# A change to a kernel

A Trainium2 kernel in Tile. Each change is traced through the code before it is run; then its result is given, and at the end why.

## The inputs

The reference program's inputs, by name, type and shape:

~~~text
x: float32 [8, 128, 512]
itok_B_2_6: int32 [8]
itok_B_3_7: int32 [8]
itok_Bx16_0_63: int32 [8, 16]
itok_B_207_1644: int32 [8]
itok_B_0_7: int32 [8]
L0_cond_W_gate: float32 [1376, 512]
L0_cond_W_up: float32 [1376, 512]
L0_cond_W_down: float32 [512, 1376]
L0_cond_A_gate: float32 [1, 16, 16, 512]
L0_cond_B_gate: float32 [1, 16, 1376, 16]
L0_cond_A_up: float32 [1, 16, 16, 512]
L0_cond_B_up: float32 [1, 16, 1376, 16]
L0_cond_A_down: float32 [1, 16, 16, 1376]
L0_cond_B_down: float32 [1, 16, 512, 16]
L0_ffn_base_W: float32 [512, 512]
L0_ffn_router_W: float32 [8, 512]
L0_ffn_lora_A: float32 [8, 512, 16]
L0_ffn_lora_B: float32 [8, 16, 512]
L1_cond_A: float32 [8, 512, 16]
L1_cond_B: float32 [8, 16, 512]
L1_ffn_A: float32 [8, 16, 512]
L1_ffn_B: float32 [8, 512, 16]
L1_ffn_Wr: float32 [8, 512]
L1_ffn_br: float32 [8]
L2_cond_Wq: float32 [4096, 512]
L2_cond_Wk: float32 [1024, 512]
L2_cond_Wv: float32 [1024, 512]
L2_cond_Wo: float32 [512, 4096]
L2_cond_q_norm_w: float32 [128]
L2_cond_k_norm_w: float32 [128]
L2_cond_k_cache: float32 [64, 32, 8, 128]
L2_cond_v_cache: float32 [64, 32, 8, 128]
L2_ffn_W: float32 [512, 512]
L2_ffn_b: float32 [512]
L2_ffn_A: float32 [512, 32]
L2_ffn_Bmat: float32 [32, 512]
L2_ffn_LiMEs: float32 [8, 32]
L3_cond_W: float32 [512, 512]
L3_cond_Wr: float32 [8, 512]
L3_cond_A: float32 [8, 16, 512]
L3_cond_B: float32 [8, 512, 16]
L3_ffn_A_w: float32 [512, 512]
L3_ffn_B_w: float32 [512, 512]
L3_ffn_Wq_w: float32 [16, 512]
L3_ffn_keys: float32 [64, 16]
~~~

## The kernel

This version passes the check below. Parts that the changes do not touch are left out, as marked.

~~~python
import itertools
import math
from contextlib import ExitStack
from types import SimpleNamespace
import concourse.bass as bass
import concourse.tile as tile
from concourse import bass_isa, mybir
from concourse._compat import with_exitstack
F32 = mybir.dt.float32
I32 = mybir.dt.int32
AF = mybir.ActivationFunctionType
ALU = mybir.AluOpType
AX = mybir.AxisListType
PSUM = bass.MemoryType.PSUM
P = 128
NB = 8
NT = NB * P
D = 512
DC = D // P
TG = NT // 512
FF = 1376
NF = (FF + P - 1) // P
HQ, HK, HD = 32, 8, 128
L = 512
LK = L + P
NQ = 8
GK = HK // NQ
REP = HQ // HK
# ... lines 29 to 40 left out
def forward(ctx: ExitStack, tc: tile.TileContext, a: dict, out: bass.AP):
    nc = tc.nc
    pe, act, dve, pool, sp = nc.tensor, nc.scalar, nc.vector, nc.gpsimd, nc.sync
    def mm(o, lhsT, rhs, start, stop):
        pe.matmul(o, lhsT, rhs, start=start, stop=stop)
    const = ctx.enter_context(tc.tile_pool(name="const", bufs=1))
# ... lines 47 to 52 left out
    rp = c1.enter_context(tc.tile_pool(name="rp", bufs=1, side="right"))
    x = xpool.tile([P, DC, NT], F32, tag="x", name="x")
    w3T, wB3T, A2T = (
        nc.dram_tensor(n, shape, F32, kind="Internal").ap()
        for n, shape in (("w3_turned", (D, D)), ("wB3_turned", (D, P)), ("A2_turned", (32, D)))
    )
    late_weights = [
        (a["base3"][d * P : (d + 1) * P, :], w3T[:, d * P : (d + 1) * P].rearrange("(b i) (q j) -> q i b j", i=32, j=32))
        for d in range(DC)
    ]
    late_weights.append((a["wB3"], wB3T.rearrange("(b i) (q j) -> q i b j", i=32, j=32)))
    late_weights.append((
        a["A2"].rearrange("(c p) r -> p c r", p=P), A2T.rearrange("i (c q j) -> q i c j", q=4, j=32)
# ... lines 66 to 73 stand in the diff
    cg = ExitStack()
    st = cg.enter_context(tc.tile_pool(name="st", bufs=2))
    def gate_weights(f, by=sp, parts=(slice(0, DC),)):
        fw = min(P, FF - f * P)
        fs = slice(f * P, f * P + fw)
        ws = [st.tile([P, DC, P], F32, tag="w" + n, name=f"w{n}_{f}") for n in "gu"]
        for cs in parts:
            for n, w in zip("gu", ws):
                by.dma_start(w[:, cs, :fw], a[f"W{n}T"].rearrange("(c p) o -> p c o", p=P)[:, cs, fs])
        return ws
    ids0_i = const.tile([P, NB], I32, tag="lora_ids_i", name="lora_ids_i")
    for c in range(DC):
        for t in (slice(0, 256), slice(256, 512)) if c == 0 else (slice(0, 512),):
            sp.dma_start(x[:, c, t], a["xT"][c * P : (c + 1) * P, t])
        if c == 0:
            first = gate_weights(0, act, (slice(0, 1), slice(1, 2), slice(2, DC)))
        if c == 1:
            sp.dma_start(ids0_i, a["lora_ids"].partition_broadcast(P))
    sp.dma_start(x[:, :, 512:NT], a["xT"].rearrange("(c p) t -> p c t", p=P)[:, :, 512:NT])
    second = gate_weights(1)
    eps = const.tile([P, 1], F32, tag="eps", name="eps")
    pool.memset(eps, EPS_RMS)
    nought = w0.tile([P, NT // 4], F32, tag="tdm", name="nought")
    dve.memset(nought, 0.0)
    ramp = w0.tile([P, P], F32, tag="ramp", name="ramp")
    p_div32 = const.tile([P, 1], F32, tag="p_div32", name="p_div32")
# ... lines 100 to 106 left out
    within32 = w0.tile([P, 32], F32, tag="within32", name="within32")
    dve.transpose(within32, ramp[:, 0:32])
    p_mod32 = within32[:, 0:1]
    def of_partition(name, l, scalar, op, r=None):
        t = const.tile([P, 1], F32, tag=name, name=name)
# ... lines 112 to 117 left out
    p_mod16 = of_partition("p_mod16", upper, -16.0, ALU.mult, p_mod32)
    p_div16 = of_partition("p_div16", p_div32, 2.0, ALU.mult, upper)
    part = of_partition("part", p_div32, 32.0, ALU.mult, p_mod32)
    ident = const.tile([P, P], F32, tag="ident", name="ident")
    block16 = const.tile([P, 8], F32, tag="block16", name="block16")
    dve.tensor_scalar(block16, eight, p_div16, None, ALU.is_equal)
    def ints(name, n, where=const):
        ti = where.tile([P, n], I32, tag=name + "_i", name=name + "_i")
# ... lines 126 to 130 left out
    def rows(name, n, where=const):
# ... lines 132 to 134 left out
    ids0 = const.tile([P, NB], F32, tag="lora_ids", name="lora_ids")
    dve.tensor_copy(ids0, ids0_i)
    sel8 = const.tile([P, 8], F32, tag="sel8", name="sel8")
    dve.tensor_tensor(sel8, ids0, block16, ALU.mult)
    row0 = const.tile([P, 1], F32, tag="row0", name="row0")
    dve.tensor_reduce(row0, sel8, AX.X, ALU.add)
    dve.tensor_scalar(row0, row0, 16.0, p_mod16, ALU.mult, ALU.add)
    row0_i = const.tile([P, 1], I32, tag="row0_i", name="row0_i")
    rows_known = dve.tensor_copy(row0_i, row0)
    dve.tensor_scalar(ident, ramp, part, None, ALU.is_equal)
    half16 = const.tile([P, 8], F32, tag="half16", name="half16")
    dve.tensor_scalar(half16, block16, 0.5, None, ALU.mult)
    block32 = const.tile([P, 4], F32, tag="block32", name="block32")
    dve.tensor_scalar(block32, eight[:, 0:4], p_div32, None, ALU.is_equal)
    lower = const.tile([P, 8, 8], F32, tag="lower", name="lower")
    dve.tensor_tensor(
        lower,
        eight.unsqueeze(1).to_broadcast([P, 8, 8]),
        eight.unsqueeze(2).to_broadcast([P, 8, 8]),
        ALU.is_lt,
    )
    ids1 = ints("adapter_ids", NB)
# ... lines 157 to 163 stand in the diff
    }
# ... lines 165 to 171 stand in the diff
            lang.unsqueeze(2).to_broadcast([P, NB, 8]),
            ALU.is_equal,
        )
        yield dve.tensor_scalar(bias3, bias3, 5.0, None, ALU.mult)
        for what, order in (("v", "p (b c j) -> p b c j"), ("k", "p (b j c) -> p b c j")):
            selp = w0.tile([P, NB, 4, 4], F32, tag="selp", name="selp_" + what)
            yield dve.tensor_tensor(
                selp,
                table.rearrange(order, b=NB, c=4),
                block32.unsqueeze(1).unsqueeze(1).to_broadcast([P, NB, 4, 4]),
                ALU.mult,
            )
            page = const.tile([P, NB * 4], F32, tag="page", name="page_" + what)
            yield dve.tensor_reduce(page.rearrange("p (b c) -> p b c", c=4), selp, AX.X, ALU.add)
            yield dve.tensor_scalar(page, page, 32.0, p_mod32, ALU.mult, ALU.add)
            for qd in range(NQ):
                yield dve.tensor_scalar(kvrow[what][:, qd, :], page, float(NQ), float(qd), ALU.mult, ALU.add)
    def load_small(dst_pool, name, shape, src, tag=None, bufs=None):
        kw = {} if bufs is None else {"bufs": bufs}
        t = dst_pool.tile(shape, F32, tag=tag or name, name=name, **kw)
        sp.dma_start(t, src)
        return t
# ... lines 194 to 217 stand in the diff
            if bias is not None:
                lb = sm.tile(n8, F32, tag="lg", name=f"lg_{tag}_{g}")
                dve.tensor_tensor(lb, lg, bias[:, g * HB : (g + 1) * HB, :], ALU.add)
                lg = lb
            mx = sm.tile([P, HB], F32, tag="mx", name=f"mx_{tag}_{g}")
            dve.tensor_reduce(mx, lg, AX.X, ALU.max)
            e = sm.tile(n8, F32, tag="e", name=f"e_{tag}_{g}")
            dve.tensor_tensor(e, lg, mx.unsqueeze(2).to_broadcast(n8), ALU.subtract)
            act.activation(e, e, AF.Exp)
            if topk:
                by = lg if topk == "logits" else e
                n88 = [P, HB, 8, 8]
                me = by.unsqueeze(3).to_broadcast(n88)
                other = by.unsqueeze(2).to_broadcast(n88)
# ... lines 232 to 234 left out
                dve.tensor_tensor(r2, other, me, ALU.is_equal)
                dve.tensor_tensor(r2, r2, lower.unsqueeze(1).to_broadcast(n88), ALU.mult)
                dve.tensor_tensor(r1, r1, r2, ALU.add)
                rank = sm.tile(n8, F32, tag="rank", name=f"rank_{tag}_{g}")
                dve.tensor_reduce(rank, r1, AX.X, ALU.add)
                dve.scalar_tensor_tensor(e, rank, 2.0, e, ALU.is_lt, ALU.mult)
            s = sm.tile([P, HB], F32, tag="s", name=f"s_{tag}_{g}")
            dve.tensor_reduce(s, e, AX.X, ALU.add)
            dve.tensor_scalar(s, s, 1.0 / mult, None, ALU.mult)
            dve.reciprocal(s, s)
            dve.tensor_tensor(e, e, s.unsqueeze(2).to_broadcast(n8), ALU.mult)
            mw = sm.tile([P, HB, P], F32, tag="mw", name=f"mw_{tag}_{g}", bufs=1)
            dve.tensor_tensor(
                mw.rearrange("p i (e r) -> p i e r", r=16),
                M[g][:, :, 0:128].rearrange("p i (e r) -> p i e r", r=16),
                e.unsqueeze(3).to_broadcast([P, HB, 8, 16]),
# ... lines 251 to 253 left out
        def mix(g, bank):
            pt = bank([P, HB, P], f"midTp_{tag}_{g}")
            for i in range(HB):
                pe.transpose(pt[:, i, :], E[g][:, i, :], ident)
            T[g] = sm.tile([P, 512], F32, tag="midT", name=f"midT_{tag}_{g}")
            act.copy(T[g], pt.rearrange("p i t -> p (i t)"))
        def outs(g, os, bank):
            tok = slice(g * 512, (g + 1) * 512)
            for o in os:
                ps = bank([P, 512], f"eo_{tag}_{g}_{o}")
                if base is not None:
                    for c in range(DC):
                        mm(ps, base[:, c, o * P : (o + 1) * P], yT[:, c, tok], c == 0, False)
                mm(ps, wB[:, o * P : (o + 1) * P], T[g], base is None, True)
                evac(o, tok, ps)
# ... lines 269 to 281 stand in the diff
    wB1 = load_small(ew, "wB1", [P, D], a["wB1"], tag="wB")
    br = rows("br", 8)
    base0 = load_small(wop, "base0", [P, DC, D], chunks(a["base0"]), tag="o7")
    with c0:
        psp = c0.enter_context(tc.tile_pool(name="psp", bufs=8, space=PSUM))
        def gathered(name, n):
            t = w0.tile([P, n], F32, tag=name, name=name)
            pool.indirect_dma_start(
                out=t, out_offset=None, in_=a[name],
                in_offset=bass.IndirectOffsetOnAxis(ap=row0_i[:, 0:1], axis=0),
            )
            return t
        idle = psp.tile([P, NT // 4], F32, tag="mm", name="idle")
        for _ in range(5):
            mm(idle, nought[:, 0:P], nought, True, True)
        Ag, Au = gathered("Ag", D), gathered("Au", D)
# ... lines 298 to 303 stand in the diff
                yield dve.transpose(spare[:, cols], Ad[:, cols])
                for q in range(4):
                    kept(sp.dma_start(
# ... lines 307 to 319 stand in the diff
            k = n // P
            r = w0.tile([P, (n + P - 1) // P, P], F32, tag=tag, name=name)
            kept(sp.dma_start(r[:, 0:k, :], src[0 : k * P].rearrange("(f p) r -> p f r", p=P)))
            if n % P:
                kept(sp.dma_start(r[: n - k * P, k, :], src[k * P : n]))
            return r
        def transposed(t, n, name, tag=None):
            k = (n + P - 1) // P
            r = w0.tile([P, k, P], F32, tag=tag or name, name=name)
            for q in range(0, k, 4):
                m = min(4, k - q)
                ps = psp.tile([P, 4, P], F32, tag="mm", name=f"{name}_{q}")
# ... lines 332 to 335 left out
                act.copy(r[:, q : q + len(full), :], ps[:, 0 : len(full), :])
                if len(full) < m:
                    w = n - (q + m - 1) * P
                    act.copy(r[:w, q + m - 1, :], ps[:w, m - 1, :])
            return r
        def quarter(j):
            return slice(j * NT // 4, (j + 1) * NT // 4)
        def slot(j):
            return slice(j * 32, (j + 1) * 32)
        def mmq(o, lhsT, rhs, start, stop):
            pe.matmul(o, lhsT, rhs, start=start, stop=stop, skip_group_check=True)
        def bank(name):
            return psp.tile([P, 2, NT // 4], F32, tag="mm", name=name)
        def pair_masked(dst, ps):
            dve.tensor_tensor(
                dst.rearrange("p (i t) -> p i t", i=2),
                ps.rearrange("p (i t) -> p i t", i=2),
                half2.unsqueeze(2).to_broadcast([P, 2, P]),
                ALU.mult,
            )
        half2 = w0.tile([P, 2], F32, tag="half2", name="half2")
        dve.tensor_reduce(half2, half16.rearrange("p (j i) -> p i j", i=2), AX.X, ALU.add)
        tgm = w0.tile([P, NT // 4], F32, tag="tgm", name="tgm")
        tum = w0.tile([P, NT // 4], F32, tag="tum", name="tum")
        def lora_in():
            AT = [transposed(t, D, n) for t, n in ((Ag, "AgT"), (Au, "AuT"))]
            ps = bank("t")
            for k in range(2):
                for c in range(DC):
                    for j in range(4):
                        mmq(ps[slot(j), k, :], AT[k][:, c, slot(j)], x[:, c, quarter(j)], k == 0 and c == 0, c == DC - 1)
            pair_masked(tgm, ps[:, 0, :])
            pair_masked(tum, ps[:, 1, :])
        h = w0.tile([P, NF, NT], F32, tag="h", name="h")
        def gates(f, ws, between):
            fw = min(P, FF - f * P)
# ... lines 372 to 382 left out
        xs = ypool.tile([P, TG, 4, 2, NT // 4], F32, tag="y", name="xs0")
        def token_blocks(g):
            return [x[:, 2 * i : 2 * i + 2, quarter(2 * g + j)] for i in range(2) for j in range(2)]
        def token_sums(g):
            b11, b12, b21, b22 = token_blocks(g)
            t1, t2, t3, t4 = (xs[:, g, k] for k in range(4))
            for o, l, r in ((t1, b12, b11), (t2, b22, t1), (t3, b22, b12), (t4, b21, t2)):
                kept(dve.tensor_tensor(o, l, r, ALU.subtract))
        def weight_sums(f, ws, by=pool):
            fw = min(P, FF - f * P)
# ... lines 393 to 401 left out
        def gates_by_seven(f, A, meanwhile):
            fw = min(P, FF - f * P)
            fs = slice(f * P, f * P + fw)
# ... lines 405 to 408 left out
            def new(name, g):
                return st.tile([P, NT // 4], F32, tag=f"{name}{g}", name=f"{name}_{f}_{g}", bufs=1)[:fw]
            B = []
            for g in range(TG):
                b11, _, b21, b22 = token_blocks(g)
                t1, t2, t3, t4 = (xs[:, g, k] for k in range(4))
# ... lines 415 to 417 left out
                kept(act.copy(p1, one[:, 0]))
                into(two[:, 0], s2, t2, True)
                into(two[:, 1], s1, t1, False)
# ... lines 421 to 432 left out
            for (W, t), at in (((Bg, tgm), ((0, 0), (1, 1))), ((Bu, tum), ((2, 0), (1, 0)))):
                for g in range(TG):
                    for i, (k, h_) in enumerate(at):
                        j = 2 * g + i
                        mmq(B[g][k][:, h_], W[slot(j), fs], t[slot(j), :], False, True)
            for g, (one, two, six, p1, u, _, _, _) in enumerate(B):
# ... lines 439 to 446 left out
        def lora_gates(f, banks):
            fw = min(P, FF - f * P)
            fs = slice(f * P, f * P + fw)
            for k, (B, t) in enumerate(((Bg, tgm), (Bu, tum))):
                for j in range(4):
                    mmq(banks[j][:fw, k, :], B[slot(j), fs], t[slot(j), :], False, True)
            for j in range(4):
                sg = st.tile([P, NT // 4], F32, tag=f"g{1 + j % 2}{j // 2}", name=f"sg_{f}_{j}", bufs=1)
                act.activation(sg[:fw], banks[j][:fw, 0, :], AF.Silu)
                dve.tensor_tensor(h[:fw, f, quarter(j)], sg[:fw], banks[j][:fw, 1, :], ALU.mult)
        NH = NF // 2
        LAST = FF - (NF - 1) * P
        wd, wl = [], []
        def down_loaded():
            for k in range(2):
                os_ = slice(2 * k * P, (2 * k + 2) * P)
                t = w0.tile([P, NF, 2 * P], F32, tag=f"wd{k}", name=f"wd_{k}")
                kept(sp.dma_start(
                    t[:, 0 : NF - 1, :],
                    a["WdT"][0 : (NF - 1) * P, os_].rearrange("(f p) o -> p f o", p=P),
                ))
                kept(sp.dma_start(t[:LAST, NF - 1, :], a["WdT"][(NF - 1) * P : FF, os_]))
                kept(sp.dma_start(t[LAST:, NF - 1, :], Bd[slot(0), os_]))
                wd.append(t)
        def last_loaded():
            wl.append([wd[k][:, NF - 1, :] for k in range(2)])
            both = w0.tile([P, 2, D], F32, tag="Bu", name="wl_12")
            ends = [w0.tile([P, 2 * P], F32, tag=t, name=f"wl_3_{t}") for t in ("tgm", "tum")]
            wl.extend([[both[:, i, 2 * k * P : (2 * k + 2) * P] for k in range(2)] for i in range(2)])
            wl.append(ends)
            for t, h_ in ((both[:, 0], slice(0, D)), (both[:, 1], slice(0, D)), (ends[0], slice(0, 2 * P)), (ends[1], slice(2 * P, D))):
                kept(sp.dma_start(t[:LAST], a["WdT"][(NF - 1) * P : FF, h_]))
            for q, t, h_ in ((1, both[:, 0], slice(0, D)), (2, both[:, 1], slice(0, D)), (3, ends[0], slice(0, 2 * P)), (3, ends[1], slice(2 * P, D))):
                kept(sp.dma_start(t[LAST:], Bd[slot(q), h_]))
# ... lines 481 to 492 left out
        def h_sums(g, t, held=lambda: None):
# ... lines 494 to 496 left out
            t1, t2, t4 = (t[:, n] for n in range(3))
            for o, l, r in ((t1, b12, b11), (t2, b22, t1), (t4, b21, t2)):
                kept(dve.tensor_tensor(o, l, r, ALU.subtract))
            held((b11, b21, b22, t1, t2, b12, t4))
            kept(dve.tensor_tensor(b12, b22, b12, ALU.subtract))
        kept = tc.keep_in_program_order
        with tc.issue_after(rows_known.ins):
            for g in range(TG):
                token_sums(g)
            A = weight_sums(1, second, dve)
        banks = gates(0, first, lora_in)
        lora_gates(0, banks)
        rot, angles, turn_angles = rotary(tc, rp, w0, lens, part, rows, kept)
        tabled = tables()
        turning = turned_by_parts(h)
# ... lines 512 to 519 stand in the diff
                down_loaded()
            if f == NF // 2:
                AW = [down_weights(0, wop.tile([P, 3, NH, P], F32, tag="os", name="wds_0"))]
        cg.close()
        st = c0.enter_context(tc.tile_pool(name="st2", bufs=2, reuse_waits="tile"))
        ranks_turned.append(loaded(down_turned, FF, "AdT", "Bg"))
        last_loaded()
        w11 = const.tile([P, 136], F32, tag="w11", name="w11")
        def weights_turned():
            for n in range(0, len(late_weights), 2):
                ts = []
                for i, (src, _) in enumerate(late_weights[n : n + 2]):
                    t = w0.tile([P, 2, D], F32, tag=("Ad", "Bg")[i], name=f"late_{n + i}")
# ... lines 533 to 536 left out
                for (_, dst), (t, m) in zip(late_weights[n : n + 2], ts):
                    kept(dve.transpose(t[:, 1, :m], t[:, 0, :m]))
                    for q in range(4):
                        kept(sp.dma_start(dst[q], t[32 * q : 32 * q + 32, 1, :m].rearrange("i (b j) -> i b j", j=32)))
                yield
        def ranks_to_ranks(wb1T):
            ps = psp.tile([P, 136], F32, tag="mm", name="w11p")
            for c in range(DC):
                mm(ps, wb1T[:, c, :], wmr1[:, c, :], c == 0, c == DC - 1)
            act.copy(w11, ps)
        tdm = w0.tile([P, NT // 4], F32, tag="tdm", name="tdm")
        def lora_down(AdT):
            ps = bank("td")
            for f in range(NF):
                fw = min(P, FF - f * P)
                for j in range(4):
                    mmq(ps[slot(j), 0, :], AdT[:fw, f, slot(j)], h[:fw, f, quarter(j)], f == 0, f == NF - 1)
            pair_masked(tdm, ps[:, 0, :])
            for j in range(4):
                act.copy(h[LAST:, NF - 1, quarter(j)], tdm[slot(j), :])
        class Down:
            def __init__(self, g, k):
                self.g, self.k = g, k
                self.even, self.odd = (bank(f"dn_{g}_{k}_{j}") for j in range(2))
                self.p1, self.u = (
                    st.tile([P, NT // 4], F32, tag=n, name=f"{n}_dn_{g}_{k}") for n in ("dp", "du")
# ... lines 563 to 568 left out
            def begin(self):
                a11, b11 = AW[self.k][0], HB_[self.g][0]
                self.into(self.even[:, 0], a11, b11, True)
                kept(act.copy(self.p1, self.even[:, 0]))
            def go_on(self):
                a11, a12, a22, s1, s2, s3, s4 = AW[self.k]
                b11, b21, b22, t1, t2, t3, t4 = HB_[self.g]
                u, p1, even, odd = self.u, self.p1, self.even, self.odd
                self.into(odd[:, 1], s1, t1, True)
# ... lines 578 to 585 left out
                for (i, j), ps in self.c.items():
                    q = 2 * self.g + j
                    mmq(ps, wl[q][self.k][:, i * P : (i + 1) * P], h[:, NF - 1, quarter(q)], False, True)
            def out(self):
                for (i, j), ps in self.c.items():
                    y = y0[:, 2 * self.k + i, quarter(2 * self.g + j)]
                    if (i, j) == (0, 0):
                        act.copy(y, ps)
# ... lines 594 to 596 left out
            return psp.tile(shape, F32, tag="mm", name=name)
        HB_ = []
# ... lines 599 to 606 left out
        h_sums(0, ypool.tile([P, 3, NH, NT // 4], F32, tag="y", name="hs_0"), meanwhile)
        turning = weights_turned()
        downs[0].go_on()
        next(turning)
        downs[1].go_on()
        h_sums(1, st.tile([P, 3, NH, NT // 4], F32, tag="hs", name="hs_1", bufs=1), HB_.append)
        y0 = ypool.tile([P, DC, NT], F32, tag="y", name="y0")
# ... lines 614 to 619 left out
        next(turning)
        mids0, route0, mix0, outs0 = experts("l0", wmr0, "probs", 2.0, None, wB0, base0, y0, add_to_x)[:4]
# ... lines 622 to 625 left out
        next(turning)
# ... lines 627 to 629 left out
    psa = ExitStack()
    with psa:
        c2 = psa.enter_context(ExitStack())
        ps_ = psa.enter_context(tc.tile_pool(name="psa", bufs=2, space=PSUM, reuse_waits="tile"))
        sums = nc.dram_tensor("sums", (HQ * NB // REP, REP * P), F32, kind="Internal").ap()
        def small_bank(shape, name):
            return ps_.tile(shape, F32, tag="av", name=name)
# ... lines 637 to 655 stand in the diff
        mids0(1, small_bank)
# ... lines 657 to 672 stand in the diff
        kept = nc.dram_tensor("kept_x", (P, DC, NT), F32, kind="Internal").ap()
        c1.close()
        cl = ExitStack()
        late = cl.enter_context(tc.tile_pool(name="late", bufs=1, side="right"))
        def bank(tag, shape, name):
            return ps_.tile(shape, F32, tag=tag, name=name, bufs=2 if tag == "av" else 3)
        def room(tag, shape, name):
            return (ypool if tag == "y" else wop).tile(shape, F32, tag=tag, name=name)
        def end_of(in_order):
            return ending(
                tc, a, out, x, ident, bias3, experts, late,
                lambda shape, name: ww.tile(shape, F32, tag="q7", name=name),
                lambda shape, name: ww.tile(shape, F32, tag="qs", name=name), room, chunks, mm, late_turned, in_order,
            )
        y2, end = att.run(late, end_of, bank, lambda: sp.dma_start(kept, x))
        c2.close()
        c3 = ExitStack()
        w3 = c3.enter_context(tc.tile_pool(name="w3", bufs=1, reuse_waits="tile"))
        ex["sm"] = c3.enter_context(tc.tile_pool(name="sm3", bufs=2, side="right", reuse_waits="tile"))
        end.open3(w3, ex["sm"])
        end.layer2(y2, bank, do=range(NB - 2, NB))
    redo_i = const.tile([P, 1], I32, tag="redo_i", name="redo_i")
    def sums_checked(behind):
        odd, all_ = (w3.tile([P, HQ * NB], F32, tag=t, name=t) for t in ("odd", "all"))
        sp.dma_start(all_, sums.rearrange("n (a c) -> (n a) c", c=HQ * NB))
# ... lines 698 to 700 left out
        some = const.tile([P, 1], F32, tag="some", name="some")
        dve.tensor_reduce(some, odd, AX.X, ALU.max)
        anyone = const.tile([P, 1], F32, tag="anyone", name="anyone")
# ... lines 704 to 708 left out
        end.layer3(lambda tag, shape, name: psp.tile(shape, F32, tag="mm", name=name), sums_checked)
    cl.close()
    redo = nc.values_load(redo_i[0:1, 0:1], min_val=0, max_val=1)
    with tc.If(redo > 0):
        sp.dma_start(x, kept)
        y2 = attention_any(tc, a, x, ident, lens, kvrow, part, ww, wop, ypool, eps, rows, chunks, mm)
        with ExitStack() as c3:
            late = c3.enter_context(tc.tile_pool(name="late_a", bufs=1, side="right"))
            w3 = c3.enter_context(tc.tile_pool(name="w3_a", bufs=1))
            ex["sm"] = c3.enter_context(tc.tile_pool(name="sm3_a", bufs=2, side="right"))
            psp = c3.enter_context(tc.tile_pool(name="ps3_a", bufs=8, space=PSUM))
            def bank(tag, shape, name):
                return psp.tile(shape, F32, tag="mm", name=name)
            end = ending(
                tc, a, out, x, ident, bias3, experts, late,
                lambda shape, name: ww.tile(shape, F32, tag="q7", name=name),
                lambda shape, name: ww.tile(shape, F32, tag="qs", name=name), room, chunks, mm, late_turned,
# ... lines 726 to 734 left out
def attention(tc, a, x, ident, lens, kvrow, part, ww, wop, ypool, sums, rot, eps, psa, c2, chunks, mm):
    nc = tc.nc
    pe, act, dve, pool, sp = nc.tensor, nc.scalar, nc.vector, nc.gpsimd, nc.sync
    NC = LK // P
    NP = NB // 2
# ... lines 740 to 744 left out
    hide = ap.tile([P, NB, 4], F32, tag="hide", name="hide")
    dve.tensor_tensor(
        hide,
        kpos.unsqueeze(1).to_broadcast([P, NB, 4]),
        lens.unsqueeze(2).to_broadcast([P, NB, 4]),
# ... lines 750 to 753 left out
    for m in ("k", "q"):
        ws = ap.tile([P, NB, HD], F32, tag="ts" + m, name="ts" + m)
        wx = ap.tile([P, NB, HD], F32, tag="tx" + m, name="tx" + m)
        for dst, w, tr in ((ws, straight[m], "cos"), (wx, crossed[m], "sin")):
            for i in range(2):
                h = slice(i * 64, (i + 1) * 64)
                pool.tensor_tensor(
                    dst[:, :, h], w[:, h].unsqueeze(1).to_broadcast([P, NB, 64]), trig[tr], ALU.mult
# ... lines 762 to 769 left out
    wk = c2.enter_context(tc.tile_pool(name="wk", bufs=2))
# ... lines 771 to 773 left out
    S = {n: {} for n in range(len(steps))}
    turned, turned_new = (
        nc.dram_tensor("turned_" + name, (len(steps), 4, 32, 4, m, 32), F32, kind="Internal").ap()
# ... lines 777 to 780 left out
    def kept(i):
        return tc.keep_in_program_order(i) if running or i.ins.engine == pool.engine else i
    def pair(n):
        p = steps[n][1]
        return slice(2 * p, 2 * p + 2)
    HW = REP * HD // 2
    def blocks(dst_pool, tag, name, n):
# ... lines 788 to 790 left out
        t1, t2, t3, t4 = (sums_[:, k] for k in range(4))
        def factors():
            for o, l, r in ((t1, b12, b11), (t2, b22, t1), (t3, b22, b12), (t4, b21, t2)):
                kept(dve.tensor_tensor(o, l, r, ALU.subtract))
                yield
        return SimpleNamespace(raw=raw, factors=factors, B=(b11, b21, b22, t1, t2, t3, t4))
    KW = HD + HW
    def weights(qd):
        W[qd] = w = blocks(ww, "q", f"q7_{qd}", KW)
        at = 0
        for m, width in (("Wk", HD), ("Wq", REP * HD), ("Wv", HD)):
# ... lines 802 to 810 left out
        for _ in ops:
            pass
    def gather(n, what):
        qd, p = steps[n]
        t = []
        for j in range(2):
# ... lines 817 to 820 left out
            for c in range(4):
                i = (2 * p + j) * 4 + c
                kept(pool.indirect_dma_start(
                    out=d[:, c, :], out_offset=None, in_=kc if what == "k" else vc,
                    in_offset=bass.IndirectOffsetOnAxis(ap=kvrow[what][:, qd, i : i + 1], axis=0),
# ... lines 826 to 828 left out
    def combine(t, a11, a12, a21, a22):
        s1, s2, s3, s4 = (t[:, k] for k in range(4))
        def ops():
# ... lines 832 to 848 left out
                late.append(late[0].tile([P, NP, 4, 2, P], F32, tag="yT", name="xs_all"))
# ... lines 850 to 856 left out
    def seven(A, B, name, u, two, out2, out4, c11, c12, c21, c22, at):
        a11, a12, a22, s1, s2, s3, s4 = A
        b11, b21, b22, t1, t2, t3, t4 = B
# ... lines 860 to 868 left out
        one = psa.tile([P, n], F32, tag="mm", name=f"{name}_one", bufs=3)
        p6, p5, fresh = two()
        six = psa.tile([P, n], F32, tag="mm", name=f"{name}_six", bufs=3)
# ... lines 872 to 896 left out
    def project(n, at={}):
# ... lines 898 to 912 left out
        S[n].update(q=q, k=k, ssq=wk.tile([P, 2, REP + 1], F32, tag="ssq", name=f"ssq_{n}"))
        def two():
            p6 = psa.tile([P, KW], F32, tag="st", name=f"q_six_{n}", bufs=3)
            return p6, psa.tile([P, KW], F32, tag="mm", name=f"q_five_{n}", bufs=3), True
# ... lines 917 to 934 left out
    def rotate(n):
        both = wk.tile([P, 2, REP + 1, HD], F32, tag="r", name=f"r_{n}", bufs=1)
# ... lines 937 to 984 left out
    def written(dst, t, by=(sp,)):
# ... lines 986 to 1067 left out
    def mix(n, j):
        v, pT = vals[n % 2 * 2 + j], S[n]["pT", j]
        S[n]["av", j] = ps = psa.tile([P, REP * P], F32, tag="av", name=f"av_{n}_{j}")
        for c in range(NC):
            kept(pe.matmul(
                ps, v[:, c, :], pT[:, c, :, :].rearrange("p i t -> p (i t)"), start=c == 0, stop=c == NC - 1,
                skip_group_check=True,
# ... lines 1075 to 1088 left out
    def leave(n, at={}):
# ... lines 1090 to 1104 left out
            t = psa.tile([P, 2, HW], F32, tag="mm", name=f"wo_two_{n}", bufs=3)
# ... lines 1106 to 1111 left out
    def scratch(shape, name):
        return wk.tile(shape, F32, tag="pT", name=name)
# ... lines 1114 to 1166 left out
        def some(ops, k=1):
# ... lines 1168 to 1289 left out
def attention_any(tc, a, x, ident, lens, kvrow, part, ww, wop, ypool, eps, rows, chunks, mm):
    nc = tc.nc
    pe, act, dve, pool, sp = nc.tensor, nc.scalar, nc.vector, nc.gpsimd, nc.sync
    y2 = ypool.tile([P, NB, D], F32, tag="y", name="y2a")
    with ExitStack() as c2:
        rp = c2.enter_context(tc.tile_pool(name="rp", bufs=1))
        psa = c2.enter_context(tc.tile_pool(name="psa", bufs=2, space=PSUM))
        with tc.tile_pool(name="ra", bufs=1) as tp:
# ... lines 1298 to 1302 left out
        with tc.tile_pool(name="kpos_i", bufs=1) as tp:
# ... lines 1304 to 1308 left out
        wk = c2.enter_context(tc.tile_pool(name="wk", bufs=2))
# ... lines 1310 to 1358 left out
        def project(qd, b):
            wkv, wq = W[qd]
            kn, vn = gather(qd, b)
            tok = slice(b * P, (b + 1) * P)
# ... lines 1363 to 1376 left out
            mask = wk.tile([P, LK], F32, tag="mask", name=f"mask_{id_}")
# ... lines 1378 to 1383 left out
            ps = psa.tile([P, 512], F32, tag="mm", name=f"kv_{id_}")
# ... lines 1385 to 1391 left out
                ps = psa.tile([P, 512], F32, tag="mm", name=f"q_{id_}_{g}")
# ... lines 1393 to 1416 left out
            ps = psa.tile([P, GK, P], F32, tag="mm", name=f"kTn_{id_}")
# ... lines 1418 to 1422 left out
                ps = psa.tile([P, 512], F32, tag="mm", name=f"kTc_{id_}_{g}")
# ... lines 1424 to 1426 left out
                ps = psa.tile([P, 512], F32, tag="mm", name=f"qTp_{id_}_{g}")
# ... lines 1428 to 1458 left out
            ps = psa.tile([P, 512], F32, tag="mm", name=f"av_{id_}")
# ... lines 1460 to 1465 left out
            ps = psa.tile([P, 512], F32, tag="mm", name=f"wo_{id_}")
# ... lines 1467 to 1509 left out
def ending(
    tc, a, out, x, ident, bias3, experts, early, tile_of_w2, tile_of_aw, room, chunks, mm, late_turned, kept=lambda i: i
):
    nc = tc.nc
    pe, act, dve, pool, sp = nc.tensor, nc.scalar, nc.vector, nc.gpsimd, nc.sync
    NE, NR = 64, 8
    NA = NT // 2 // P
    HB = NB // TG
    WR = 136 + NE
    def half(g):
        return slice(g * 512, (g + 1) * 512)
    def slot(j):
        return slice(j * 32, (j + 1) * 32)
# ... lines 1523 to 1545 left out
        for _ in range(3):
            yield
        ps = bank("mm", [P, DC, 8], "alp")
# ... lines 1549 to 1560 left out
            Y2T.append(early.tile([P, DC, NT], F32, tag="yT", name="y2T"))
        ps = bank("mm", [P, DC, P], f"y2T_{b}")
# ... lines 1563 to 1567 left out
            Y2T.append(early.tile([P, DC, NT], F32, tag="yT", name="y2T"))
# ... lines 1569 to 1584 left out
        ps = bank("mm", [P, NT // 4], "z2")
# ... lines 1586 to 1590 left out
        ps = bank("mm", [P, P], "hdT")
# ... lines 1592 to 1599 left out
        ps = bank("mm", [P, NA, 32], "hd")
# ... lines 1601 to 1606 left out
    def product(q, tags, bank, at=range(2), begun=False, part=slice(None)):
# ... lines 1608 to 1694 left out
    def open3(w3, ex_sm):
# ... lines 1696 to 1712 left out
        L3.wmr = w3.tile([P, DC, WR], F32, tag="wmr3", name="wmr3")
# ... lines 1714 to 1717 left out
    def copied(shape, name, ps, dst=None):
# ... lines 1719 to 1722 left out
        ps = bank("mm", [P, D], "qwp")
# ... lines 1724 to 1726 left out
        ps = bank("mm", [P, P], "qbp")
# ... lines 1728 to 1731 left out
        ps = bank("mm", [P, DC, NE], "fkp")
# ... lines 1733 to 1735 left out
        ps = bank("mm", [P, NE], "gkp")
# ... lines 1737 to 1746 left out
    def right_sums(b11, b12, b21, b22, t):
        t1, t2, t3, t4 = (t[:, k] for k in range(4))
# ... lines 1749 to 1755 left out
    class Seven:
        def __init__(self, name, bank, A, B, apart=False):
# ... lines 1758 to 1777 left out
        def lead(self):
            a11, a12, a22, s1, s2, s3, s4 = self.A
            b11, b21, b22, t1, t2, t3, t4 = self.B
# ... lines 1781 to 1787 left out
        def close(self):
            a11, a12, a22, s1, s2, s3, s4 = self.A
            b11, b21, b22, t1, t2, t3, t4 = self.B
# ... lines 1791 to 1795 left out
    S = {}
# ... lines 1797 to 1817 left out
        ps = bank("mm", [P, D], "gp")
# ... lines 1819 to 1822 left out
    def scores(g, bank):
        M, T = L3.steps[4:]
        w3 = L3.w3
        n64 = [P, HB, NE]
        ps = bank("mm", n64, f"sc3_{g}")
# ... lines 1828 to 1855 left out
    def ranks(g, bank):
        T = L3.steps[5]
# ... lines 1858 to 1879 left out
    def turned(g, bank):
        for i in range(HB):
            b = g * HB + i
# ... lines 1883 to 1885 left out
            act.copy(L3.zgT[:, :, b * P : (b + 1) * P], ps)
# ... lines 1887 to 1895 left out
    def summed_up(g, k):
        f = S["o", g, k]
        for (i, j), (ps, more) in reversed(f.c.items()):
            o = 2 * k + i
            tok = slice(g * 512 + j * 256, g * 512 + (j + 1) * 256)
            t = x[:, o, tok]
            if more is not None:
                dve.tensor_tensor(t, t, more, ALU.add)
    def last_out(g, k):
        f = S["o", g, k]
        for ij in ((1, 1), (0, 1), (0, 0), (1, 0)):
            o = 2 * k + ij[0]
            n = P if f.apart and ij == (1, 0) else 2 * P
            for h in range(0, 2 * P, n):
                by = act if g and (ij == (0, 1) or h) else sp
                ps = f.c[ij][0][:, h : h + n]
                tok = slice(g * 512 + ij[1] * 256 + h, g * 512 + ij[1] * 256 + h + n)
                t = x[:, o, tok]
                dve.tensor_tensor(t, ps, t, ALU.add)
                by.dma_start(out[o * P : (o + 1) * P, tok], t)
    def layer2(y2, bank, do=range(NB)):
        begun = (0, 0) in H
        if begun:
            product(0, ("st", "st"), bank, part=slice(12, 15))
        for b in do:
            turn(y2, b, bank)
        if begun:
            product(0, ("st", "st"), bank, part=slice(15, 16))
# ... lines 1924 to 1944 left out
    def layer3(bank, between=lambda behind: None):
# ... lines 1946 to 1976 left out
        both = [S["o", 1, k] for k in range(2)]
        for k, f in enumerate(both):
            f.lead()
            summed_up(1, k)
        for k, f in enumerate(both):
# ... lines 1982 to 1987 left out
def arrays_of(i):
# ... lines 1989 to 1991 left out
    h["xT"] = i["x"].reshape(NT, D).T
# ... lines 1993 to 1995 left out
    ):
        h[name] = i[key].reshape(-1)
    h["WgT"], h["WuT"], h["WdT"] = i["L0_cond_W_gate"].T, i["L0_cond_W_up"].T, i["L0_cond_W_down"].T
    h["Ag"] = i["L0_cond_A_gate"].reshape(256, D)
    h["Au"] = i["L0_cond_A_up"].reshape(256, D)
    h["Ad"] = i["L0_cond_A_down"].reshape(256, FF)
    h["Bg"] = i["L0_cond_B_gate"][0].transpose(0, 2, 1).reshape(256, FF)
    h["Bu"] = i["L0_cond_B_up"][0].transpose(0, 2, 1).reshape(256, FF)
    h["Bd"] = i["L0_cond_B_down"][0].transpose(0, 2, 1).reshape(256, D)
    def mid_and_router(A, router):
        return np.concatenate([A, router.T], axis=1)
# ... lines 2007 to 2013 stand in the diff
    h["br"] = i["L1_ffn_br"]
    h["WqT"], h["WkT"], h["WvT"], h["WoT"] = (i[f"L2_cond_W{n}"].T for n in "qkvo")
    h["q_norm"], h["k_norm"] = i["L2_cond_q_norm_w"], i["L2_cond_k_norm_w"]
    h["k_cache"], h["v_cache"] = i["L2_cond_k_cache"], i["L2_cond_v_cache"]
    h["inv_freq"] = (1.0 / 10000.0 ** (np.arange(0, HD, 2) / HD)).astype(np.float32)
    h["W2T"] = i["L2_ffn_W"].T
    h["A2"], h["Bmat"] = i["L2_ffn_A"], i["L2_ffn_Bmat"]
    h["Li"], h["LiT"] = i["L2_ffn_LiMEs"], i["L2_ffn_LiMEs"].T
    h["b2c"] = i["L2_ffn_b"].reshape(DC, P).T
    h["b8"] = i["L2_ffn_b"][0:8]
    h["wmr3"] = mid_and_router(i["L3_cond_A"].reshape(128, D).T, i["L3_cond_Wr"])
    h["wB3"] = i["L3_cond_B"].transpose(0, 2, 1).reshape(128, D)
    h["base3"] = i["L3_cond_W"].T
    h["AwT"], h["BwT"] = i["L3_ffn_A_w"].T, i["L3_ffn_B_w"].T
    h["Wq3"], h["keysT"] = i["L3_ffn_Wq_w"].T, i["L3_ffn_keys"].T
    return {k: np.ascontiguousarray(v) for k, v in h.items()}
def kernel(**inputs):
# ... lines 2031 to 2035 left out
    for name, v in arrays_of(inputs).items():
        arrays[f"in_{name}"] = v
        a[name] = nc.dram_tensor(f"in_{name}", v.shape, mybir.dt.from_np(v.dtype), kind="ExternalInput").ap()
    out = nc.dram_tensor("out_0", (D, NT), F32, kind="ExternalOutput").ap()
# ... lines 2040 to 2042 left out
    return np.ascontiguousarray(r.results[0]["out_0"].T).reshape(NB, P, D)
~~~

## The check

Each version is built for the chip and then run in the instruction-level simulator with its race detector on. The run must end, and the outputs must be finite and agree with the reference within bounds. A version can fail by a data race, a semaphore race, a deadlock, NaN or inf, wrong values, a read of memory that it has not written, or a refusal by the build. The simulator fills memory that was never written with NaN and refuses most reads of bytes that still belong to an earlier tile. Tile gives a tile its slot at its first write; tiles of one tag take their slots in the order in which the code first writes them, while other ready work may be reordered; a deadlock over slots is found when the kernel is built. The race detector takes semaphore waits and drains, with what follows from them, as order. Queue order serves between TensorE's matmuls and transposes, except in the row-tile case below; on another engine it does not order a compute instruction's write after an earlier compute instruction's read, whatever the distance. It also counts as data races, when nothing orders them, two engines on one PSUM bank and 32-partition quadrant, reads included; two matmuls from different row tiles of one tiling mode into one bank and quadrant; and two Pool instructions in which different Q7 cores both read or both write the same 16 partitions, the cores being counted from each operand's start partition. A wait on an engine's compute instruction covers its earlier compute instructions. Most reads of SBUF or PSUM bytes last written under another tensor's name are refused, padding included.

## Change 1, to the kernel above

~~~diff
--- before.py
+++ after.py
@@ -66,8 +66,9 @@
     ))
     y2_turned = nc.dram_tensor("y2_turned", (NB - 2, 32, 4 * DC, 4, 32), F32, kind="Internal").ap()
     late_turned = w3T, wB3T, A2T, y2_turned
-    down_turned, adapter_turned = (
-        nc.dram_tensor(n, (rows_, P), F32, kind="Internal").ap() for n, rows_ in (("AdT", FF), ("wb1T", D))
+    down_turned, adapter_turned, first_turned = (
+        nc.dram_tensor(n, (rows_, P), F32, kind="Internal").ap()
+        for n, rows_ in (("AdT", FF), ("wb1T", D), ("wa1T", D))
     )
     c0 = ExitStack()
     w0 = c0.enter_context(tc.tile_pool(name="w0", bufs=1))
@@ -157,7 +158,9 @@
     lens = ints("seqlens", NB)
     lang = ints("lang_ids", NB)
     table = ints("block_table", NB * 16, w0)
-    mask1 = const.tile([P, NB], F32, tag="mask1", name="mask1")
+    own2 = const.tile([P, 2], F32, tag="own2", name="own2")
+    row1 = const.tile([P, 1], F32, tag="row1", name="row1")
+    row1_i = const.tile([P, 1], I32, tag="row1_i", name="row1_i")
     bias3 = const.tile([P, NB, 8], F32, tag="bias3", name="bias3")
     kvrow = {
         what: const.tile([P, NQ, NB * 4], I32, tag="kvrow_" + what, name="kvrow_" + what) for what in "vk"
@@ -165,7 +168,15 @@
     def tables():
         for tf, ti in to_float:
             yield dve.tensor_copy(tf, ti)
-        yield dve.tensor_scalar(mask1, ids1, p_div16, None, ALU.is_equal)
+        of_slot = w0.tile([P, NB], F32, tag="of_slot", name="of_slot")
+        yield dve.tensor_tensor(
+            of_slot.rearrange("p (s i) -> p s i", i=2), ids1.rearrange("p (i s) -> p s i", i=2),
+            block16.rearrange("p (s i) -> p s i", i=2), ALU.mult,
+        )
+        yield dve.tensor_reduce(row1, of_slot, AX.X, ALU.add)
+        yield dve.tensor_scalar(row1, row1, 16.0, p_mod16, ALU.mult, ALU.add)
+        yield dve.tensor_copy(row1_i, row1)
+        yield dve.tensor_reduce(own2, block16.rearrange("p (s i) -> p i s", i=2), AX.X, ALU.add)
         yield dve.tensor_tensor(
             bias3,
             eight.unsqueeze(1).to_broadcast([P, NB, 8]),
@@ -194,24 +205,27 @@
     def chunks(ap):
         return ap.rearrange("(c p) o -> p c o", p=P)
     HB = NB // TG
-    def experts(tag, wmr, topk, mult, bias, wB, base, yT, evac, mid_of=None, width=136):
+    def experts(tag, wmr, topk, mult, bias, wB, base, yT, evac, mid_into=None, width=136):
         M, E, T = {}, {}, {}
         sm = ex["sm"]
-        def operands(tok):
-            if mid_of:
-                return mid_of(tok)
-            return [(yT[:, c, tok], wmr[:, c, :]) for c in range(DC)]
         def mids(g, bank):
             m = sm.tile([P, HB, width], F32, tag="mid", name=f"mid_{tag}_{g}")
+            M[g] = m
+            if mid_into:
+                both = [bank([P, 2, width], f"midp_{tag}_{g}_{j}") for j in range(HB // 2)]
+                for i in range(2):
+                    for j, ps in enumerate(both):
+                        mid_into(ps[:, i, :], g, 2 * j + i)
+                for j, ps in enumerate(both):
+                    act.copy(m[:, 2 * j : 2 * j + 2, :], ps)
+                return
             for j in range(HB // 2):
                 ps = bank([P, 2, width], f"midp_{tag}_{g}_{j}")
                 for i in range(2):
                     t0 = (g * HB + 2 * j + i) * P
-                    ops = operands(slice(t0, t0 + P))
-                    for k, (l, r) in enumerate(ops):
-                        mm(ps[:, i, :], l, r, k == 0, k == len(ops) - 1)
+                    for c in range(DC):
+                        mm(ps[:, i, :], yT[:, c, t0 : t0 + P], wmr[:, c, :], c == 0, c == DC - 1)
                 act.copy(m[:, 2 * j : 2 * j + 2, :], ps)
-            M[g] = m
         def route(g):
             n8 = [P, HB, 8]
             lg = M[g][:, :, 128:136]
@@ -269,13 +283,6 @@
         return mids, route, mix, outs, M, T
     def add_to_x(o, tok, ps):
         dve.tensor_tensor(x[:, o, tok], ps, x[:, o, tok], ALU.add)
-    def block_masked(dst, ps, mask, g):
-        return dve.tensor_tensor(
-            dst.rearrange("p (b t) -> p b t", t=P),
-            ps.rearrange("p (b t) -> p b t", t=P),
-            mask[:, 4 * g : 4 * g + 4].unsqueeze(2).to_broadcast([P, 4, P]),
-            ALU.mult,
-        )
     wmr0 = load_small(ew, "wmr0", [P, DC, 136], chunks(a["wmr0"]), tag="wmr")
     wB0 = load_small(ew, "wB0", [P, D], a["wB0"], tag="wB")
     wmr1 = load_small(ew, "wmr1", [P, DC, 136], chunks(a["wmr1"]), tag="wmr")
@@ -298,6 +305,11 @@
         Bg, Bu = gathered("Bg", FF), gathered("Bu", FF)
         Ad, Bd = gathered("Ad", FF), gathered("Bd", D)
         def turned_by_parts(h):
+            for f, name in ((NF - 4, "wa1"), (NF - 3, "wb1")):
+                kept(pool.indirect_dma_start(
+                    out=h[:, f, 0:D], out_offset=None, in_=a[name],
+                    in_offset=bass.IndirectOffsetOnAxis(ap=row1_i[:, 0:1], axis=0),
+                ))
             spare = h[:, NF - 2 : NF, :].rearrange("p f t -> p (f t)")
             half = 672
             for cols in (slice(0, half), slice(half, FF)):
@@ -307,13 +319,13 @@
                         down_turned[cols].rearrange("(b i) (q j) -> q i b j", i=32, j=32)[q],
                         spare[32 * q : 32 * q + 32, cols].rearrange("i (b j) -> i b j", j=32),
                     ))
-            kept(sp.dma_start(h[:, NF - 3, 0:D], a["wb1"]))
-            yield dve.transpose(h[:, NF - 3, D : 2 * D], h[:, NF - 3, 0:D])
-            for q in range(4):
-                kept(sp.dma_start(
-                    adapter_turned.rearrange("(b i) (q j) -> q i b j", i=32, j=32)[q],
-                    h[32 * q : 32 * q + 32, NF - 3, D : 2 * D].rearrange("i (b j) -> i b j", j=32),
-                ))
+            for f, home in ((NF - 4, first_turned), (NF - 3, adapter_turned)):
+                yield dve.transpose(h[:, f, D : 2 * D], h[:, f, 0:D])
+                for q in range(4):
+                    kept(sp.dma_start(
+                        home.rearrange("(b i) (q j) -> q i b j", i=32, j=32)[q],
+                        h[32 * q : 32 * q + 32, f, D : 2 * D].rearrange("i (b j) -> i b j", j=32),
+                    ))
             ranks_turned.append(loaded(adapter_turned, D, "wb1T", "AgT"))
         ranks_turned = []
         def loaded(src, n, name, tag):
@@ -512,8 +524,8 @@
         for f in range(1, NF):
             after = f + 1 < NF and weight_sums(f + 1, gate_weights(f + 1))
             gates_by_seven(f, A, itertools.chain(
-                itertools.islice(tabled, 15) if f < 3 else itertools.islice(angles, 3),
-                itertools.islice(turning, 3 <= f < 7),
+                itertools.islice(tabled, 17) if f < 3 else itertools.islice(angles, 3),
+                itertools.islice(turning, 3 <= f < 8),
             ))
             A = after
             if f == 2:
@@ -637,19 +649,24 @@
         def large_bank(shape, name):
             return ps_.tile(shape, F32, tag="st", name=name, bufs=3)
         att = attention(tc, a, x, ident, lens, kvrow, part, ww, wop, ypool, sums, rot, eps, ps_, c2, chunks, mm)
-        l1 = att.scratch([P, DC * P + NT], "l1")
+        l1 = att.scratch([P, DC * P + TG * P], "l1")
         wa1 = l1[:, 0 : DC * P].rearrange("p (c r) -> p c r", c=DC)
-        sp.dma_start(wa1, chunks(a["wa1"]))
-        t1 = l1[:, DC * P : DC * P + NT]
+        sp.dma_start(wa1, chunks(first_turned))
+        t1 = l1[:, DC * P :].rearrange("p (g t) -> p g t", g=TG)
+        def slot(j):
+            return slice(32 * j, 32 * j + 32)
+        def in_slot(o, lhsT, rhs, start, stop):
+            pe.matmul(o, lhsT, rhs, start=start, stop=stop, skip_group_check=True)
         def adapt(g):
-            tok = slice(g * 512, (g + 1) * 512)
-            ps = small_bank([P, 512], f"t1_{g}")
+            ps = small_bank([P, P], f"t1_{g}")
             for c in range(DC):
-                mm(ps, wa1[:, c, :], x[:, c, tok], c == 0, c == DC - 1)
-            return block_masked(t1[:, tok], ps, mask1, g)
+                for j in range(HB):
+                    b = g * HB + j
+                    in_slot(ps[slot(j), :], wa1[:, c, slot(j)], x[:, c, b * P : (b + 1) * P], c == 0, c == DC - 1)
+            return dve.tensor_scalar(t1[:, g, :], ps, own2[:, g : g + 1], None, ALU.mult)
         mids1, route1, mix1, outs1 = experts(
             "l1", None, None, 16.0, br.unsqueeze(1).to_broadcast([P, NB, 8]), wB1, None, None, add_to_x,
-            mid_of=lambda tok: [(t1[:, tok], w11)],
+            mid_into=lambda o, g, j: in_slot(o, t1[slot(j), g, :], w11[slot(j), :], True, True),
         )[:4]
         mix0(0, large_bank)
         outs0(0, (0, 1), large_bank)
@@ -657,16 +674,19 @@
         route0(1)
         outs0(0, (2, 3), large_bank)
         mix0(1, small_bank)
-        outs0(1, (0, 1), large_bank)
+        outs0(1, (0,), large_bank)
         adapted = adapt(0)
-        outs0(1, (2, 3), large_bank)
+        outs0(1, (1,), large_bank)
         mids1(0, small_bank)
         route1(0)
+        outs0(1, (2,), large_bank)
         att.begin()
         att.begun(adapted)
+        mix1(0, small_bank)
+        outs0(1, (3,), large_bank)
+        outs1(0, (0, 1, 2), large_bank)
         adapt(1)
-        mix1(0, small_bank)
-        outs1(0, range(DC), large_bank)
+        outs1(0, (3,), large_bank)
         mids1(1, small_bank)
         route1(1)
         att.first(lambda: mix1(1, small_bank), lambda *o: outs1(1, o, large_bank))
@@ -2007,7 +2027,7 @@
     h["wmr0"] = mid_and_router(i["L0_ffn_lora_A"].transpose(1, 0, 2).reshape(D, 128), i["L0_ffn_router_W"])
     h["wB0"] = i["L0_ffn_lora_B"].reshape(128, D)
     h["base0"] = i["L0_ffn_base_W"].T
-    h["wa1"] = i["L1_cond_B"].reshape(128, D).T
+    h["wa1"] = i["L1_cond_B"].reshape(128, D)
     h["wb1"] = i["L1_cond_A"].transpose(0, 2, 1).reshape(128, D)
     h["wmr1"] = mid_and_router(i["L1_ffn_A"].reshape(128, D).T, i["L1_ffn_Wr"])
     h["wB1"] = i["L1_ffn_B"].transpose(0, 2, 1).reshape(128, D)
~~~

### Trace

1. The diff in order.
- A third Internal DRAM tensor `first_turned` ("wa1T", D x P).
- `mask1` goes. `own2` [P,2], `row1`, `row1_i` [P,1] arrive in `const`.
- `tables()` loses one op and gains five, with `of_slot` in `w0`.
- `experts` swaps `mid_of` for `mid_into`. That branch holds two banks at once and writes them alternately.
- `block_masked` goes.
- `turned_by_parts` gathers `wa1` and `wb1` by `row1_i` into h rows NF-4=7 and NF-3=8, and turns both.
- The `islice` limits become 17 and `3 <= f < 8`.
- `l1` shrinks to 512+256 columns. `adapt` uses column tiles and `mids1` uses row tiles, both in "av" banks.
- The outs/mix/adapt order changes. The host `wa1` loses its transpose.

2. Row numbers. `of_slot[p,s,i] = ids1[p, 4i+s] * block16[p, 2s+i]`, and `block16[p,q]` is 1 at q = p//16. For p=0: s=0, i=0, block 0. For p=16: s=0, i=1, block 4. For p=112: s=3, i=1, block 7. So slot s holds block s in its lower 16 rows and block 4+s in its upper 16. `row1 = 16*id + p%16`, at most 127 for eight adapters, which stays inside the 128-row `wa1`. `own2[p,i]` sums block16[p,2s+i] over s, giving 1 where (p//16)%2 == i. That matches g=i, j=s. The integer copy precedes any gather in the generator. The values are right.

3. Are `tables()` and `turning` drained? The table generator grows by four yields (one out, five in) and its allowance grows from 30 to 34, so it is no worse off. `row1_i` comes right after the `to_float` copies, whose list is left out. The visible remainder of the old generator is 1+2+22=25 and the old limit 30, so about five fit. `row1_i` is therefore emitted at f=1, ahead of the gather at f=3. `turning` now has 2+2=4 yields and a tail, needing five nexts: f=3,4,5,6,7. The tail appends `wb1T` at f=7, before cg.close.

4. Does a gate overwrite h[:,7] too soon? Next 1 (f=3) gathers both rows, next 3 (f=5) transposes h[:,7], and next 4 (f=6) stores it and transposes h[:,8]. At f=7, `gates_by_seven` writes h[:,7]. The store was emitted at f=6, so Tile tracks the write-after-read. h[:,8] is stored at f=7 and rewritten at f=8. Order holds.

5. Turned layout. The DVE transpose gives out[32q+i,32b+j] = in[32q+j,32b+i]. The store puts that at home[32b+i,32q+j], so first_turned[d,p] = gathered[p,d]. `chunks(first_turned)` gives [128, 4, 128], matching `wa1`. The source and destination halves 0:512 and 512:1024 of h do not overlap. `w11` is built from the equally permuted `wb1T`, so its rank rows match those of `t1`.

6. `adapt`. For c in 0..3 and j in 0..3 the output is ps[32j:32j+32], lhsT is wa1[:,c,32j..] with K=128, and rhs is x for block 4g+j. All use the full row span and differ in column tile and quadrant. Per the Trainium skill's PSUM page, `first_mm` clears only the quadrants written, so interleaved groups in four quadrants keep their partial sums. The DVE then reads a PSUM [P,128] fp32 tensor and an SBUF pointer scalar into SBUF, which is legal. `t1[:, g, :]` fills all partitions, with zeros where the other half owns the rows.

7. `mids1(0)`. `both` is two "av" tiles, and bufs=2 for that tag, so both fit once earlier readers finish. The write order by hand:
- i=0, j=0: bank A columns 0:136, `t1[0:32,0,:]`, w11[0:32]: row tile 0.
- i=0, j=1: bank B columns 0:136, block 2: row tile 2.
- i=1, j=0: bank A columns 136:272, block 1, partitions 32:64: row tile 1.
- i=1, j=1: bank B columns 136:272, block 3: row tile 3.

Each has K=32 and M=128, so each writes all four quadrants of its bank.

8. What orders row tile 0 before row tile 1 in bank A? Both are TensorE, so there is queue order and no completion wait. The check says queue order does not serve across row tiles, and it names two matmuls from different row tiles of one tiling mode into one bank and quadrant as a race. The skill's PSUM page quotes the same rule and reports that such writes raise a collision or give wrong sums. Disjoint columns do not help, because the rule goes by bank and quadrant.

9. Could some wait fall in between? The matmul to bank B at i=0 may wait for B's slot, but that wait concerns the earlier reader of B, issued before bank A's new write. It covers no completion of row tile 0's matmul. `act.copy(m...)` comes only after both i trips, since the copy loop stands after the nested loops. Nothing on PE waits on ACT or DVE work that depends on the first write. Tile's bank tracking gives two TensorE instructions queue order only. The alternation of A and B adds distance, not a semaphore.

10. Did the existing code meet the same case? In `lora_gates`, banks[j] gets only slot(j). In `gates_by_seven`, k=0 and k=2 take only j=2g, and k=1 takes only j=2g+1. Each bank there sees a single 32-row tile. The new branch is different, with two per bank.

11. Remaining order. `adapt(1)` comes after outs0(1,(3,)), so every x chunk of half 1 is complete. `adapt(0)` precedes outs1(0). "midT" has two slots: T0[0], T0[1], then T1[0] takes the first slot, whose readers outs0(0,...) are already emitted. outs0(1,(3,)) still reads T0[1] in the other slot. `mw` with one slot is read by mix0(1) before route1(0) writes again. No cycle shows. What `att.begin` and `att.begun` do is left out.

12. Weighing. Indices, lifetimes and generator counts close. The fault is in `mid_into=lambda o, g, j: in_slot(o, t1[slot(j), g, :], w11[slot(j), :], True, True)`: row tiles 0 and 1 into bank A and 2 and 3 into bank B, unordered on every schedule and repeated in `mids1(1)`. The values would be right if it ran in order. The forecast is that the race detector stops this version at mids1(0).

Verdict before the run: it fails with a data race (chance of passing: 8 in 100).

### Result

The version failed with a data race.

~~~text
PsumBankConflict: PSUM bank conflict (core 0): PE WRITE(midp_l1_0_0_1822) and the earlier PE WRITE(midp_l1_0_0_1822) both use PSUM bank 3, partitions 0-31, and nothing orders them: the earlier instruction is PE instruction #736 and engine PE is only synchronized with PE instructions through #730. PSUM collision: two Tensor Engine matmuls from different row tiles (stationary operands at SBUF partitions 0 and 32, tiling mode 32x128) write the same PSUM bank quadrant (partitions 0-127 and 0-127) without ordering. The PE array runs different row tiles of one tiling mode concurrently; on trn2 this is NRT error 1004 (PSUM_COLLISION) at 4 or more fp32 columns per matmul and silently wrong sums at 1-2 columns.
Prior Instruction I-1824 :  PE Matmult wait:S[DVE_49]>=344 out=[dt.float32@midp_l1_0_0_1822_set:[[272, 128], [1, 136]]] in=[dt.float32@w11_1295_set:[[136, 32], [1, 136]], dt.float32@l1_1703_set+512:[[768, 32], [1, 128]]] start_tensor_calc=True stop_tensor_calc=True tile_size=(32, 128) tile_position=(0, 0) 
Current Instruction I-1826 :  PE Matmult out=[dt.float32@midp_l1_0_0_1822_set+136:[[272, 128], [1, 136]]] in=[dt.float32@w11_1295_set+4352:[[136, 32], [1, 136]], dt.float32@l1_1703_set+25088:[[768, 32], [1, 128]]] start_tensor_calc=True stop_tensor_calc=True tile_size=(32, 128) tile_position=(32, 0)  update:S[PE_49]+=3
~~~

## Trying a fix

Steps 7 to 9 found it: `midp_l1_0_0` is bank A; I-1824 is row tile 0 at column 0, I-1826 row tile 1 at +136, and PE is synchronized only through #730, short of #736. Giving each row tile its own bank, or a completed evacuation first, would cure it.

~~~diff
--- before.py
+++ after.py
@@ -213,10 +213,8 @@
             M[g] = m
             if mid_into:
-                both = [bank([P, 2, width], f"midp_{tag}_{g}_{j}") for j in range(HB // 2)]
-                for i in range(2):
-                    for j, ps in enumerate(both):
-                        mid_into(ps[:, i, :], g, 2 * j + i)
-                for j, ps in enumerate(both):
-                    act.copy(m[:, 2 * j : 2 * j + 2, :], ps)
+                for j in range(HB):
+                    ps = bank([P, width], f"midp_{tag}_{g}_{j}")
+                    mid_into(ps, g, j)
+                    act.copy(m[:, j, :], ps)
                 return
             for j in range(HB // 2):
~~~

Each tile now receives one row tile's matmul. With two "av" slots, blocks 2 and 3 reuse banks only after the ACT copies of blocks 0 and 1, and each copy waited for its matmul, so PE is ordered through ACT. At most two banks are held, as before, and the four copies fill `m`. The remaining risk is a fault hidden later, in the reordered calls around `att.begin` or in left-out attention code; that seems small. Chance of passing: 87 in 100.

The patched version passed the check.

The run confirms that one tile per row tile, evacuated before its bank is reused, removes the race in the simulator; the patched version was not run on a chip. The patch cures the fault: two row tiles that share a bank are now separated by a completed copy. The matmul of block 2 now waits for the copy of block 0 and that of block 3 for the copy of block 1, and the ACT copies per call go from two to four. The same lines serve `mids1(1)`.

## Why change 1 failed

The rule is in the check and in the PSUM page of the Trainium skill: queue order does not serve across row tiles of one tiling mode, and the hazard goes by bank and quadrant, so disjoint columns do not help. Before the change, `mids` used all 128 rows of `t1[:, tok]` and `w11`, hence no separate row tiles. The page measured error 1004 at four or more fp32 columns; these matmuls have 136, so a chip can meet the same fault.

The trace in hindsight. Steps 7 to 9 decided it: they enumerated the row tiles, applied the bank-and-quadrant rule and excluded any wait between. Step 11 rested on left-out lines for the slot count of "midT" and for where `mw` is read. The start of `tables()` in step 3 also rested on an unprinted list length. The patched version keeps the row gathers, the turned layout, `adapt` and the new call order, so those doubts are settled for the simulator only. The repeat in `mids1(1)` is not named by the message; it follows from the same code.

To carry over. When a change makes matmuls read slices of the contraction partitions, list for each PSUM bank and quadrant which row tiles write it. Two row tiles of one mode must not write the same bank and quadrant without a completion wait or an explicit drain between them, even in disjoint columns.
